# A change to a kernel

A Trainium2 kernel in raw Bass. Each change is traced through the code before it is run; then its result is given, and at the end why.

## The inputs

From the reference program:

~~~python
kernel_name = 'mk_gnn_preln_d4_gnn_r8_a6dd3f'
~~~

The reference program's inputs, by name, type and shape:

~~~text
x: float32 [6250, 64]
src: int32 [200000]
dst: int32 [200000]
edge_attr_16: float32 [200000, 16]
edge_attr_32: float32 [200000, 32]
L0_gnn_W_msg: float32 [2, 144, 128]
L0_gnn_b_msg: float32 [2, 128]
L0_gnn_W_ih: float32 [2, 192, 128]
L0_gnn_W_hh: float32 [2, 192, 64]
L0_gnn_b_ih: float32 [2, 192]
L0_gnn_b_hh: float32 [2, 192]
L1_gnn_W1: float32 [64, 128]
L1_gnn_b1: float32 [128]
L1_gnn_W2: float32 [128, 64]
L1_gnn_b2: float32 [64]
L2_gnn_W_l: float32 [64, 64]
L2_gnn_b_l: float32 [64]
L2_gnn_W_r: float32 [64, 64]
L2_gnn_W_e: float32 [16, 64]
L2_gnn_b_e: float32 [64]
L3_gnn_W1: float32 [64, 160]
L3_gnn_b1: float32 [64]
L3_gnn_W2: float32 [64, 64]
L3_gnn_b2: float32 [64]
L3_gnn_w_ih: float32 [192, 64]
L3_gnn_w_hh: float32 [192, 64]
L3_gnn_b_ih: float32 [192]
L3_gnn_b_hh: float32 [192]
~~~

## The kernel

This version passes the check below. Parts that the changes do not touch are left out, as marked.

~~~python
import concourse.bass as bass
from concourse import mybir
from contextlib import ExitStack
P = 128
N = 6250
E = 200000
H = 64
F16, F32 = 16, 32
NT = -(-N // P)
TB = 4
NB = -(-NT // TB)
NTP = NB * TB
CH = -(-E // P)
CHE = CH + 12
CHP = 13 * P
PAD_DST = 8191
GC = 6
TH = 3
GMAX = (CH + GC) * 171 >> 10
NG = -(-CH // GC)
RING = 8
AHEAD = 4
DEEP = 4
PAD_C = NG * GC
NV = NG - 1 + NT
VW = 316
VB = VW // 4 - 1
GL = NG + 3
FAR = 4096.0
SC = 6
SMAX = -(-(CH + 1) // (2 * SC))
RAW = 2 * 2 * SC
RBG = 4
RBLK = RBG * RAW
RBMAX = -(-SMAX // RBG)
EPS = 1e-5
DW = 8
WT = P // DW
NW = NT * WT
WL = 16
WK = 7
WP = NW // WK
WC = NT * DW
GW = 3
GF = 4
GS = GF + 2
WARM = 16
NTQ = (NT + 3) // 4
CHB = CH + 5
DENSE = 4
ONES_F = 0x42600000
SHIFTED_F = 0x42000000
GWMAX = -(-(CH + GW) // GW)
TC = NT * P
E16W = F16 + 1
HX = H + 2 + E16W
SCALE = 8.0
BIG_BITS = 0x40404040
# ... lines 59 to 65 left out
ALU = mybir.AluOpType
ACT = mybir.ActivationFunctionType
AX = mybir.AxisListType.X
ds = bass.ds
def gnn(nc, D, out):
    with ExitStack() as ctx:
        def sb(name, shape, dt=f32):
            return ctx.enter_context(nc.sbuf_tensor(name, shape, dt))
        def ps(name, shape):
            return ctx.enter_context(nc.psum_tensor(name, shape, f32))
        def sem(name):
            return ctx.enter_context(nc.semaphore(name))
# ... lines 78 to 80 left out
        def part(width):
            used[0] += width
            assert used[0] <= CHE * E16W
            return arena[:, used[0] - width:used[0]]
        def part3(n, f):
            return part(n * f).rearrange("p (n f) -> p n f", f=f)
# ... lines 87 to 107 left out
        rcnt = sb("rcnt", [P, NTP])
        has = sb("has", [P, NTP])
        src_i = sb("src_i", [P, CHP], i32)
        dst_s = sb("dst_s", [P, CHP], i16)
# ... lines 112 to 120 left out
        pcol_i = sb("pcol_i", [P, 1], i32)
        pcol = sb("pcol", [P, 1])
        tbase = sb("tbase", [P, NTP])
        ident = sb("ident", [P, P])
        ident_h = sb("ident_h", [P, P], bf16)
        ones_c = sb("ones_c", [P, 1])
        zrow_h = sb("zrow_h", [1, WC], bf16)
        W = {k: sb("sb_" + k, list(a.shape)) for k, a in D.items() if k[0] == "w"}
# ... lines 129 to 137 left out
        VR = 4
# ... lines 139 to 167 left out
        def build_part(width):
            bp[0] += width
            assert bp[0] <= CHE * E16W
            return arena[:, bp[0] - width:bp[0]]
# ... lines 172 to 178 left out
        HI = GW * WC // 4
# ... lines 180 to 205 left out
        def late_part(width):
            lp[0] += width
            assert lp[0] <= 2 * CHP
            return late[:, lp[0] - width:lp[0]]
        def late_part3(n, f):
            return late_part(n * f).rearrange("p (n f) -> p n f", f=f)
        def parts3(a):
            return a.bitcast(bf16).rearrange("p (n f) -> p n f", f=3 * H)
# ... lines 214 to 217 left out
        def edge_part(width):
            edge_used[0] += width
            assert edge_used[0] <= 3 * CHP
            return scr[:, edge_used[0] - width:edge_used[0]]
        grow = edge_part(RING * GC * H).rearrange("p (r n f) -> p r n f", r=RING, f=H)
        msg_w = auxT_w[:, 0:DEEP * GC * 3 * H]
        msg = msg_w.rearrange("p (q n k f) -> p q n k f", q=DEEP, k=3, f=H)
        msg_h = msg_w.bitcast(bf16).rearrange("p (q n k f w) -> p q n k f w", q=DEEP, k=3, f=H, w=2)[:, :, :, :, :, 1]
        net_used = [0]
        def net_part():
            net_used[0] += DEEP * GC * P // 2
            assert net_used[0] <= TC
            return arena[:, net_used[0] - DEEP * GC * P // 2:net_used[0]]
        masks = net_part().bitcast(bf16).rearrange("p (q d j) -> p q d j", q=DEEP, j=GC)
        onehotT = net_part().bitcast(bf16).rearrange("p (q e) -> p q e", q=DEEP)
        dst_rows = net_part().bitcast(bf16).rearrange("p (q e) -> p q e", q=DEEP)
        e32t = net_part()[0:2 * F32, :].rearrange("p (q e) -> p q e", q=DEEP)
        drel = sb("drel", [P, 4, GC], i16)
        gath_w = late_part(GC * 3 * H // 2)
        gath = parts3(gath_w)
        qblk = gath_w[:, 0:TB * H].rearrange("p (n f) -> p n f", f=H)
        qsp = hsp[1]
        hstage = late_part3(TB, HX)
        hT = late_part(TB * P)[0:HX, :]
        uT_odd = aT
        hT_odd = late[0:HX, 0:TB * P]
        rz = late_part3(TB, 2 * H)
        rest0 = late_part3(TB, H)
        rest1 = late_part3(TB, H)
        ps_front = ps("ps_front", [P, 3, 512])
        ps_back = ps("ps_back", [P, 3, 512])
        ps_zz = ps_front[:, 0:2, :]
        ps_t = ps_front[:, 2, :]
        ps_a = ps_back[:, 0, :]
        ps_m = ps_back[:, 1, :]
        ps_acc = ps_back[:, 2, :]
        ps_z = [ps_zz[:, 0, :], ps_zz[:, 1, :]]
        ps_g_odd = ps_zz[:, :, :].rearrange("p b (c f) -> p (b c) f", f=256)
        ps_g = ps("ps_g", [P, TB, 256])
        ps_d = ps_g[:, :, :].rearrange("p (b c) f -> p b (c f)", b=2)
        ps_pq = ps_acc[:, :].rearrange("p (n f) -> p n f", f=2 * H)
        edge_z = [z[:, :, 0:2 * 3 * H].rearrange("p b (c k f) -> p b c k f", c=2, k=3) for z in (ps_front, ps_back)]
        bank_w = [ps_z[0], ps_z[1], ps_t, ps_a]
        bank_c = [ps_t, ps_a, ps_m]
        table = nc.dram_tensor("table", (NT * P, 3 * H), bf16).ap()
        ptable = nc.dram_tensor("ptable", (NT * P, H), f32).ap()
        a_dram = nc.dram_tensor("a_dram", (NT, P, TC // 4), f32).ap()
        low_dram = nc.dram_tensor("low_dram", (CHP * P,), bf16).ap()
        s_x = sem("s_x")
        s_load = sem("s_load")
        s_cst = sem("s_cst")
        s_cum = sem("s_cum")
        s_rel = sem("s_rel")
        s_relf = sem("s_relf")
        s_ones = sem("s_ones")
        s_cumd = sem("s_cumd")
        s_mm = sem("s_mm")
        s_dst = sem("s_dst")
        s_edge = sem("s_edge")
        s_zero = sem("s_zero")
        s_bnd = sem("s_bnd")
        s_bndf = sem("s_bndf")
        s_tab = sem("s_tab")
        s_wsem = sem("s_wsem")
        s_keys = sem("s_keys")
        s_woh = [sem(f"s_woh{i}") for i in range(GS)]
        s_win = sem("s_win")
        s_winf = [sem(f"s_winf{i}") for i in range(GF)]
        s_at = [sem("s_at0"), sem("s_at1")]
        s_ast = [sem("s_ast0"), sem("s_ast1")]
        s_atf = [sem("s_atf0"), sem("s_atf1")]
        s_build = sem("s_build")
        s_al = [sem(f"s_al{j}") for j in range(4)]
        s_alf = [sem(f"s_alf{j}") for j in range(4)]
        s_or = sem("s_or")
        s_d = sem("s_d")
        s_df = sem("s_df")
        s_sp1 = sem("s_sp1")
        s_sp2 = sem("s_sp2")
        s_hsp = sem("s_hsp")
        s_flag1 = sem("s_flag1")
        s_flag = sem("s_flag")
        s_v = sem("s_v")
        s_pool = sem("s_pool")
        s_sq = sem("s_sq")
        s_sqd = sem("s_sqd")
        s_oh = sem("s_oh")
        s_ohT = sem("s_ohT")
        s_seg = [sem(f"s_seg{b}") for b in range(TH)]
        s_e16 = sem("s_e16")
# ... lines 308 to 322 left out
        s_accf = sem("s_accf")
        s_et = [sem(f"s_et{q}") for q in range(DEEP)]
        s_db = [sem(f"s_db{q}") for q in range(DEEP)]
        s_sg = sem("s_sg")
        s_done = sem("s_done")
# ... lines 328 to 363 left out
        def upper(a):
            return a.bitcast(bf16).rearrange("p n (f w) -> p n f w", w=2)[:, :, :, 1]
        def bc(ap2, n):
            return ap2.unsqueeze(2).broadcast_to([ap2.shape[0], ap2.shape[1], n])
        def first_chunk(eng, lo, g, size=GC, last=CH + GC - 1):
            return nc.s_assert_within(eng.snap(lo + g * size), 0, last, skip_runtime_bounds_check_because=
                                      "the last group starts at or below this chunk")
        def visits(eng, block, first, last):
            lim = [(0, PAD_C), (0, PAD_C), (0, NT - 1), (0, NT - 1), (1, NG), (0, PAD_C)]
            _, vals = nc.values_load_multi_w_load_instructions(
                visit_tab[0:1, ds(block, 1), first:last, :].rearrange("o b a w -> o (b a w)"), engines=[eng.engine],
                min_val=0, max_val=PAD_C, skip_runtime_bounds_check_because="groups, chunks and tiles of the visits")
            vals = [nc.s_assert_within(r, *lim[first + k // 4], skip_runtime_bounds_check_because="the counts bound it")
                    for k, r in enumerate(vals)]
            return [vals[m::4] for m in range(4)]
        def all_visits(eng, first, last, visit):
            for n, regs in enumerate(visits(eng, 0, first, last)):
                visit(n, n, *regs)
            with eng.Fori(1, NV // 4 - 1) as i:
                for m, regs in enumerate(visits(eng, i, first, last)):
                    visit(None, m, *regs)
            for n0 in (NV // 4 * 4 - 4, NV // 4 * 4):
                for m, regs in enumerate(visits(eng, n0 // 4, first, last)):
                    if n0 + m < NV:
                        visit(n0 + m, m, *regs)
        def load_runs(eng, words, lims):
            _, vals = nc.values_load_multi_w_load_instructions(
                words, engines=[eng.engine], min_val=0, max_val=CH,
                skip_runtime_bounds_check_because="chunk numbers and counts")
            return [nc.s_assert_within(r, 0, lims[k // (len(vals) // len(lims))],
                                       skip_runtime_bounds_check_because="the search bounds it")
                    for k, r in enumerate(vals)]
        def load_range(eng, t, which=(0, 1)):
            lim = [(0, CH - 1), (1, GMAX), (0, NT * GMAX), (1, SMAX), (1, RBMAX), (1, RBG), (0, CH - 1), (1, RBMAX)]
            k0, k1 = which[0], which[-1] + 1
            _, vals = nc.values_load_multi_w_load_instructions(
                tile_tab[0:1, ds(t, 1), k0:k1].rearrange("o w a -> o (w a)"), engines=[eng.engine],
                min_val=0, max_val=NT * GMAX, skip_runtime_bounds_check_because="chunk numbers and counts")
            return [nc.s_assert_within(vals[k - k0], *lim[k], skip_runtime_bounds_check_because="the search bounds it")
                    for k in which]
# ... lines 404 to 408 left out
        SPLIT = [(0, 13), (13, 26), (26, 39), (39, NT)]
        PT_B = 8
        PT_SPLIT = [(0, PT_B * TB), (PT_B * TB, NT)]
        block = ctx.enter_context(nc.Block())
        @block.sync
        def _(sp):
# ... lines 415 to 422 left out
            def store(t, b):
                sp.wait_ge(s_at[b], 1)
                sp.sem_inc(s_at[b], -1)
                sp.dma_start(a_dram[ds(t, 1), :, :].rearrange("o p c -> p (o c)"), amat_w[b]).then_inc(s_ast[b], 16)
            def stored(b):
                sp.wait_ge(s_ast[b], 16)
                sp.sem_inc(s_ast[b], -16)
                sp.sem_inc(s_atf[b], 1)
# ... lines 431 to 439 left out
            def load_tile(t, b):
                sp.wait_ge(s_alf[b], 1)
                sp.sem_inc(s_alf[b], -1)
                sp.dma_start(amat_w[b], a_dram[ds(t, 1), :, :].rearrange("o p c -> p (o c)")).then_inc(s_al[b], 16)
            def dense():
                with sp.Fori(0, NT // 4) as i:
                    for b in range(4):
                        load_tile(i * 4 + b, b)
                load_tile(NT - 1, 0)
            def write_table(k):
                sp.dma_start(table.rearrange("(t p) f -> p t f", p=P), hsp[k % 2][:, :, :]).then_inc(s_tw, 16)
                sp.wait_ge(s_tw, 16)
                sp.sem_inc(s_tw, -16)
                sp.sem_inc(s_twd, 1)
# ... lines 454 to 478 left out
            def group(g, r, landed):
                if isinstance(g, int) and not AHEAD <= g < NG - RING + AHEAD:
                    pass
                else:
                    done = sp.value_load(group_tab[0:1, ds(g - AHEAD, 1)], min_val=1, max_val=NV)
                    sp.wait_ge(s_done, done)
                    sp.sem_inc(s_free, 1)
                sp.wait_ge(s_row[r], landed)
                sp.sem_inc(s_land, 1)
# ... lines 488 to 500 left out
        def _(pool):
# ... lines 502 to 524 left out
            pool.memset(zrow_h[:, :], 0.0)
            pool.memset(ones_c[:, :], 1.0).then_inc(s_ones, 1)
            pool.memset(flag[:, :], 0)
            pool.memset(aux[:, :, :], 0.0)
# ... lines 529 to 532 left out
            def residues(pair):
                for b, c in pair:
                    features = e16a[:, ds(c, SC), :]
                    pool.wait_ge(s_e3f, 1)
                    pool.sem_inc(s_e3f, -1)
                    pool.tensor_tensor(eparts[:, b, 1, :, :], features, upper(features), ALU.subtract).then_inc(s_pool, 1)
                for b, c in pair:
                    pool.wait_ge(s_pool, 1)
                    pool.sem_inc(s_pool, -1)
                    pool.tensor_tensor(eparts[:, b, 2, :, :], eparts[:, b, 1, :, :], eparts_h[:, b, 1, :, :],
                                       ALU.subtract).then_inc(s_e3, 1)
            with pool.Fori(0, NV // 4) as i:
                four = [(m, c) for m, (c,) in enumerate(visits(pool, i, 0, 1))]
                residues(four[0:2])
                residues(four[2:4])
            residues([(m, c) for m, (c,) in enumerate(visits(pool, NV // 4, 0, 1))][0:NV % 4])
            pool.wait_ge(s_last, 1)
            pool.sem_inc(s_last, -1)
# ... lines 551 to 575 left out
            def after(ins):
                ins.then_inc(s_pool, 1)
                pool.wait_ge(s_pool, 1)
                pool.sem_inc(s_pool, -1)
            def split_block(parts, n):
                pool.wait_ge(s_hb, 1)
                pool.sem_inc(s_hb, -1)
                r0, r1 = rest0[:, 0:n, :], rest1[:, 0:n, :]
                after(pool.tensor_copy(r0, qblk[:, 0:n, :]))
                pool.sem_inc(s_qf, 1)
                after(pool.tensor_copy(parts[:, :, 0:H], r0))
                after(pool.tensor_tensor(r1, r0, parts[:, :, 0:H], ALU.subtract))
                after(pool.tensor_copy(parts[:, :, H:2 * H], r1))
                after(pool.tensor_tensor(r0, r1, parts[:, :, H:2 * H], ALU.subtract))
                after(pool.tensor_copy(parts[:, :, 2 * H:3 * H], r0))
            def split_blocks(k):
                to = hsp[(k + 1) % 2]
                with pool.Fori(0, NB - 1) as b:
                    split_block(to[:, ds(b * TB, TB), :], TB)
                t = (NB - 1) * TB
                split_block(to[:, t:NT, :], NT - t)
                pool.sem_inc(s_hsp, 1)
                if k < 4:
                    pool.sem_inc(s_hrdy, 1)
# ... lines 600 to 614 left out
        def _(act):
            def norm():
                act.wait_ge(s_sq, 1)
                act.sem_inc(s_sq, -1)
                act.activation(pair[:, :, 0:H], pair[:, :, H:], ACT.Square).then_inc(s_sqd, 1)
                act.wait_ge(s_sq, 1)
                act.sem_inc(s_sq, -1)
                act.activation(rstd[:, :], rstd[:, :], ACT.Sqrt).then_inc(s_sqd, 1)
            def copy_uT(to=uT):
                act.wait_ge(s_tp, 1)
                act.sem_inc(s_tp, -1)
                act.sem_inc(s_stgf, 1)
                act.copy(to[:, :], ps_t[:, :]).then_inc(s_uT, 1)
            def copy_hT(to=hT):
                act.copy(to[:, :], ps_m[0:HX, :]).then_inc(s_hT, 1)
            def gates(g):
                act.wait_ge(s_gt, 1)
                act.sem_inc(s_gt, -1)
                act.wait_ge(s_rzf, 1)
                act.sem_inc(s_rzf, -1)
                act.activation(rz[:, :, :], g[:, :, H:3 * H], ACT.Sigmoid).then_inc(s_rz, 1)
                act.wait_ge(s_cd, 1)
                act.sem_inc(s_cd, -1)
                act.activation(cand[:, :, :], cand[:, :, :], ACT.Tanh).then_inc(s_th, 1)
            def gru():
                act.preload_act_table(ACT.Sigmoid)
                def turned(odd):
                    copy_uT(uT_odd if odd else uT)
                    copy_hT(hT_odd if odd else hT)
                def block(odd, more=True):
                    gates(ps_g_odd if odd else ps_g)
                    if more:
                        turned(odd)
                turned(False)
                turned(True)
                with act.Fori(0, NB // 2 - 1):
                    block(False)
                    block(True)
                block(False)
                block(True, False)
                block(False, False)
            def split(parts, rows, rest, scale=1.0):
                for i in range(len(SPLIT)):
                    t0, t1 = SPLIT[i]
                    if i == 0:
                        act.wait_ge(s_sp1, 1)
                        act.sem_inc(s_sp1, -1)
                    act.activation(parts[:, t0:t1, 0:H], rows[:, t0:t1, :], ACT.Copy, scale=scale).then_inc(s_sp2, 1)
                for p in (1, 2):
                    for t0, t1 in SPLIT:
# ... lines 665 to 672 left out
            def relative(c, t, m):
                act.wait_ge(s_relf, 1)
                act.sem_inc(s_relf, -1)
                act.activation(drel[:, m, :], dst_s[:, ds(c, GC)], ACT.Identity, bias=tbase[:, ds(t, 1)]).then_inc(s_rel, 1)
            def features(n, m, c, c2, t2):
                act.wait_ge(s_e1f, 1)
                act.sem_inc(s_e1f, -1)
                act.copy(eparts[:, m, 0, :, :], e16a[:, ds(c, SC), :]).then_inc(s_e1, 1)
                if n is None or n + 2 < NV:
                    relative(c2, t2, (m + 2) % 4)
            t1 = act.value_load(visit_tab[0:1, 0:1, 3, 3:4].rearrange("o b w -> o (b w)"), min_val=0, max_val=NT - 1)
# ... lines 684 to 696 left out
            def all_keys(t, b):
                return act.activation(keys[:, b * CHP:(b + 1) * CHP, :], bc(lokey, 2), ACT.Identity,
                                      bias=neg_base[:, t:t + 1])
            def tile_keys(before, b):
                lo, n = load_range(act, before, (6, 7))
                with act.Fori(0, n) as g:
                    c = first_chunk(act, lo, g, RBG * 2 * SC, CH - 1)
                    act.activation(keys[:, ds(c + b * CHP, RBG * 2 * SC), :], bc(lokey[:, ds(c, RBG * 2 * SC)], 2),
                                   ACT.Identity, bias=neg_base[:, ds(before + 1, 1)])
                act.drain().then_inc(s_keys, 1)
            def build_tile(b):
                act.wait_ge(s_atf[b], 1)
                act.sem_inc(s_atf[b], -1)
                for w in range(WT):
                    act.wait_ge(s_win, 1)
                    act.sem_inc(s_win, -1)
                    act.sem_inc(s_woh[w % GF], 1)
                    act.activation(amat[b][:, :, w * DW:(w + 1) * DW],
                                   bank_w[w % GF][:, 0:WC].rearrange("p (s d) -> p s d", d=DW), ACT.Copy,
                                   scale=1.0 / SCALE, saturate=False).then_inc(s_winf[w % GF], 1)
                act.drain().then_inc(s_at[b], 1)
            act.wait_ge(s_build, 1)
# ... lines 719 to 739 left out
            def product(op):
                act.wait_ge(s_a, 1)
                act.sem_inc(s_a, -1)
                op().then_inc(s_aT, 1)
            def root():
                act.preload_act_table(ACT.Sqrt)
                act.wait_ge(s_sq, 1)
                act.sem_inc(s_sq, -1)
                act.activation(rstd4[:, :], rstd4[:, :], ACT.Sqrt).then_inc(s_sqd, 1)
# ... lines 749 to 751 left out
            gates(ps_g)
            act.sem_inc(s_gtf, 1)
            with act.Fori(1, NB):
                copy_uT()
                copy_hT()
                root()
                act.preload_act_table(ACT.Sigmoid)
                gates(ps_g)
                act.sem_inc(s_gtf, 1)
            root()
            with act.Fori(0, NB):
                copy_uT()
                product(lambda: act.activation(aT[:, :], ps_a[:, :], ACT.Relu, bias=W["w_b1c"][:, 0:1]))
            act.preload_act_table(ACT.Sqrt)
            with act.Fori(0, NB):
                root()
            def late_hT():
                act.wait_ge(s_tp, 1)
                act.sem_inc(s_tp, -1)
                copy_hT()
            def mean_block(after):
                copy_uT()
                product(lambda: act.copy(aT[0:H, :], ps_a[0:H, :]))
                after()
                root()
            mean_block(lambda: None)
            with act.Fori(1, NB):
                mean_block(late_hT)
            late_hT()
            def edge_rows(c, m):
                act.dma_start(dst_rows[:, m, :], low_dram[ds(c * P, GC * P)].partition_broadcast(P)).then_inc(s_db[m], 16)
                act.dma_start(e32t[:, m, :], D["e32g"][ds(c * (P * F32), GC * P * F32)].rearrange(
                    "(k e) -> k e", k=2 * F32)).then_inc(s_et[m], 16)
            def visit(n, m, c):
                act.wait_ge(s_y, 1)
                act.sem_inc(s_y, -1)
                act.activation(msg[:, m, :, 0, :], msg[:, m, :, 2, :], ACT.Relu).then_inc(s_r1, 1)
                if n is None or n + DEEP < NV:
                    edge_rows(c, m)
            for m, (c,) in enumerate(visits(act, 0, 0, 1)):
                edge_rows(c, m)
            all_visits(act, 5, 6, visit)
            gru()
        @block.tensor
        def _(pe):
            def zero_acc(stop):
                return pe.matmul(ps_acc[:, 0:3 * H], zrow_h[0:1, 0:P], zrow_h[0:1, 0:3 * H], start=not stop, stop=stop)
            def spread(k):
                total = pe.value_load(tile_tab[0:1, NT:NT + 1, 2], min_val=0, max_val=NT * GMAX)
                first = pe.snap(total * k * big)
                with pe.Fori(0, NT) as t:
                    (ng,) = load_range(pe, t, (1,))
                    before = pe.value_load(tile_tab[0:1, ds(t, 1), 2:3].rearrange("o w a -> o (w a)"), min_val=0, max_val=NT * GMAX)
                    pe.wait_ge(s_accf, 1)
                    pe.sem_inc(s_accf, -1)
                    zero_acc(False)
                    def add(g):
                        landed = pe.snap((first + before + g + 1) * 16)
                        for b in range(TH):
                            pe.wait_ge(s_oh, 1)
                            pe.sem_inc(s_oh, -1)
                            for j in (2 * b, 2 * b + 1):
                                pe.wait_ge(s_g[j], landed)
                                m = pe.matmul(ps_acc[:, 0:3 * H], onehot[:, j, :], gath[:, j, :], start=False, stop=False)
                            m.then_inc(s_seg[b], 1)
                            pe.drain().then_inc(s_gf[b], 1)
                    with pe.Fori(0, ng) as g:
                        add(g)
                    zero_acc(True).then_inc(s_acc, 1)
            def edge_net():
                def new(t, m):
                    z = (ps_front, ps_back)[m % 2]
                    pe.wait_ge(s_ohT, 1)
                    pe.sem_inc(s_ohT, -1)
                    for j in range(GC):
                        pe.matmul(z[:, j // 2, j % 2 * 3 * H:(j % 2 + 1) * 3 * H], onehotT[:, m, j * P:(j + 1) * P],
                                  qsp[:, ds(t, 1), :], start=j % 2 == 0, stop=False)
                    for b in range(TH):
                        last = pe.matmul(edge_z[m % 2][:, b, :, 0, :], e32t[:, m, b * P:(b + 1) * P],
                                         W["w_e3"][:, :].rearrange("p (c f) -> p c f", f=H), start=False, stop=True)
                    last.then_inc(s_z, 1)
                def seg(m):
                    pe.wait_ge(s_rl, 1)
                    pe.sem_inc(s_rl, -1)
                    for j in range(GC):
                        last = pe.matmul(ps_d[:, m % 2, 0:3 * H], masks[:, m, :, j], msg_h[:, m, j, :, :],
                                         start=j == 0, stop=j == GC - 1)
                    last.then_inc(s_sg, 1)
                def visit(n, m, t):
                    if n is None or n + 2 < NV:
                        new(t, (m + 2) % DEEP)
                    seg(m)
                new(0, 0)
# ... lines 845 to 847 left out
            def front(u, hh):
                pe.wait_ge(s_stg, 1)
                pe.sem_inc(s_stg, -1)
                if u:
                    for j in range(TB):
                        last = pe.transpose(ps_t[:, j * P:(j + 1) * P], stage[:, j, :], ident[:, :])
                if hh:
                    for j in range(TB):
                        last = pe.transpose(ps_m[0:HX, j * P:(j + 1) * P], hstage[:, j, :], ident[:, :])
                last.then_inc(s_tp, 1)
            def turned():
                pe.wait_ge(s_uT, 1)
                pe.sem_inc(s_uT, -1)
                pe.wait_ge(s_hT, 1)
                pe.sem_inc(s_hT, -1)
            def gate_products(k, odd=False):
                g, u, hh = (ps_g_odd, uT_odd, hT_odd) if odd else (ps_g, uT, hT)
                for j in range(TB):
                    col = slice(j * P, (j + 1) * P)
                    pe.matmul(g[:, j, :], hh[:, col], W[f"w_h{k}"][:, :], start=True, stop=False)
                    last = pe.matmul(g[:, j, 0:3 * H], u[:, col], W[f"w_i{k}"][:, :], start=False, stop=True)
                last.then_inc(s_gt, 1)
            def gru(k):
                def block(odd, more=True):
                    gate_products(k, odd)
                    for i in range(WARM):
                        pe.matmul(ps_a[:, 0:P], ident_h[:, :], ident_h[:, :], start=True, stop=True)
                    turned()
                    if more:
                        front(True, True)
                front(True, True)
                turned()
                front(True, True)
                with pe.Fori(0, NB // 2 - 1):
                    block(False)
                    block(True)
                block(False)
                block(True, False)
                gate_products(k)
            def tile(k, b):
                pe.wait_ge(s_al[b], 16)
                pe.sem_inc(s_al[b], -16)
                pe.wait_ge(s_df, 1)
                pe.sem_inc(s_df, -1)
                for i in range(NT):
                    last = pe.matmul(ps_z[b % 2][:, 0:3 * H], amat[b][:, i, :], hsp[k % 2][:, i, :],
                                     start=(i == 0), stop=(i == NT - 1))
                last.then_inc(s_d, 1)
            def dense(k):
                with pe.Fori(0, NT // 4):
                    for b in range(4):
                        tile(k, b)
                tile(k, 0)
            def late_rows():
                pe.wait_ge(s_hst, 1)
                pe.sem_inc(s_hst, -1)
                for j in range(TB):
                    last = pe.transpose(ps_m[0:HX, j * P:(j + 1) * P], hstage[:, j, :], ident[:, :])
                last.then_inc(s_tp, 1)
            def late_products():
                pe.wait_ge(s_hT, 1)
                pe.sem_inc(s_hT, -1)
                pe.wait_ge(s_accf, 1)
                pe.sem_inc(s_accf, -1)
                for j in range(TB):
                    last = pe.matmul(ps_pq[:, j, :], hT[0:H + 2, j * P:(j + 1) * P], W["w_pq"][:, :], start=True, stop=True)
                last.then_inc(s_pq, 1)
            def layer(k, first=None, second=None, hh=None, pq=False):
                def turn():
                    front(True, hh is not None)
                def product(b):
                    pe.wait_ge(s_uT, 1)
                    pe.sem_inc(s_uT, -1)
                    first(b).then_inc(s_a, 1)
                def gates():
                    if hh is None:
                        pe.wait_ge(s_aT, 1)
                        pe.sem_inc(s_aT, -1)
                    else:
                        turned()
                    pe.wait_ge(s_gtf, 1)
                    pe.sem_inc(s_gtf, -1)
                    if hh is None:
                        for j in range(TB):
                            last = second(j, slice(j * P, (j + 1) * P))
# ... lines 933 to 935 left out
                def block(b, late, tiles=(None, None, None)):
                    if tiles[0] is not None:
                        tile(k, tiles[0])
                    turn()
                    if tiles[1] is not None:
                        tile(k, tiles[1])
                    if hh is not None:
                        gates()
                    else:
                        product(b)
                    if late:
                        late_rows()
                    if tiles[2] is not None:
                        tile(k, tiles[2])
                    if late:
                        late_products()
                    if hh is None:
                        gates()
                pe.wait_ge(s_hsp, 1)
# ... lines 955 to 984 left out
                        def product(u, j, **flags):
                            return pe.matmul(bank_w[i][:, 0:WC], oh_lo[u][:, j, :], oh_hi[u][:, j, :],
                                             **{"start": False, "stop": False, **flags})
# ... lines 988 to 1014 left out
            for k in range(3):
                m = pe.matmul(ps_acc[:, k:k + 1], rowg[:, k, 0:P].rearrange("o p -> o p"), ones_c[0:1, 0:1], start=True, stop=True)
            m.then_inc(s_cols, 1)
            pe.wait_ge(s_ge, 1)
# ... lines 1019 to 1025 left out
            def feature_sums(m):
                pe.wait_ge(s_e1, 1)
                pe.sem_inc(s_e1, -1)
                pe.wait_ge(s_e3, 1)
                pe.sem_inc(s_e3, -1)
                pe.wait_ge(s_oh, 1)
                pe.sem_inc(s_oh, -1)
                for j in range(SC):
                    last = pe.matmul(bank_w[m][:, 0:3 * E16W], otile[:, m, :, j], eparts_h[:, m, :, j, :],
                                     start=j == 0, stop=j == SC - 1)
                last.then_inc(s_st, 1)
            with pe.Fori(0, NV // 4):
                for m in range(4):
                    feature_sums(m)
            for m in range(NV % 4):
                feature_sums(m)
            pe.wait_ge(s_cum, 1)
# ... lines 1043 to 1075 left out
            pe.sem_inc(s_or, -1)
            pe.matmul(ps_m[0:1, 0:1], ones_c[:, :], lohi[:, 7:8], start=True, stop=True).then_inc(s_flag1, 1)
            pe.wait_ge(s_flag, 1)
            pe.sem_inc(s_flag, -1)
# ... lines 1080 to 1092 left out
            def mean(b):
                pe.matmul(ps_a[:, :], W["w_l"][:, :], uT[:, :], start=True, stop=False)
                return pe.matmul(ps_a[:, :], W["w_le"][:, :], auxT[:, ds(b * (TB * P), TB * P)], start=False, stop=True)
# ... lines 1096 to 1101 left out
        def _(v):
            def link(ins):
                ins.then_inc(s_v, 1)
                v.wait_ge(s_v, 1)
                v.sem_inc(s_v, -1)
            def block_of(buf, b):
                return buf[:, ds(b * TB, TB), :]
# ... lines 1109 to 1132 left out
                link(v.tensor_scalar(rstd4[:, :], rstd4[:, :], 1.0 / H, EPS, ALU.mult, ALU.add))
                v.reciprocal(rstd4[:, :], rstd4[:, :]).then_inc(s_sq, 1)
                v.wait_ge(s_sqd, 1)
                v.sem_inc(s_sqd, -1)
                link(v.scalar_tensor_tensor(out=block_of(h, b), in0=cand[:, :, :], scalar=0.0,
                                            in1=bc(rstd4[:, :], H), op0=ALU.max, op1=ALU.mult))
            def make_onehots(c, b):
                v.wait_ge(s_seg[b], 1)
                v.sem_inc(s_seg[b], -1)
                v.tensor_tensor(onehot[:, 2 * b:2 * b + 2, :], bc(dst_s[:, ds(c + 2 * b, 2)], P),
                                itile[:, :].unsqueeze(1).broadcast_to([P, 2, P]), ALU.is_equal).then_inc(s_oh, 1)
            def tile_sum(t):
                v.wait_ge(s_acc, 1)
                v.sem_inc(s_acc, -1)
                link(v.tensor_reduce(pair[:, ds(t, 1), 0:H],
                                     ps_acc[:, 0:3 * H].rearrange("p (k f) -> p f k", k=3), AX, ALU.add))
                v.sem_inc(s_accf, 1)
            def spread():
                with v.Fori(0, NT) as t:
                    lo, ng = load_range(v, t)
                    link(v.tensor_scalar(itile[:, :], iota_h[:, 0:P], tbase[:, ds(t, 1)], None, ALU.subtract))
                    with v.Fori(0, ng) as g:
                        c = first_chunk(v, lo, g)
                        for b in range(TH):
                            make_onehots(c, b)
                    tile_sum(t)
                link(v.tensor_scalar(pair[:, 0:NT, 0:H], pair[:, 0:NT, 0:H], 1.0 / SCALE, None, ALU.mult))
            def edge_net():
                def mask(m, n2):
                    return v.tensor_tensor(masks[:, m, :, :], drel[:, n2, :].unsqueeze(1).broadcast_to([P, P, GC]),
                                           itiles[:, :, :], ALU.is_equal)
                def relative(c, t, n2):
                    return v.tensor_scalar(drel[:, n2, :], dst_s[:, ds(c, GC)], tbase[:, ds(t, 1)], None, ALU.add)
                def turned(m):
                    v.wait_ge(s_db[m], 16)
                    v.sem_inc(s_db[m], -16)
                    v.wait_ge(s_et[m], 16)
                    v.sem_inc(s_et[m], -16)
                    v.tensor_scalar(onehotT[:, m, :], dst_rows[:, m, :], pcol[:, 0:1], None, ALU.is_equal).then_inc(s_ohT, 1)
                def summed(m):
                    v.wait_ge(s_sg, 1)
                    v.sem_inc(s_sg, -1)
                    return v.tensor_reduce(red[:, m % 2, :], ps_d[:, m % 2, 0:3 * H].rearrange("p (k f) -> p f k", k=3),
                                           AX, ALU.add)
                def total(t, m):
                    sums = pair[:, ds(t, 1), 0:H].rearrange("p t f -> p (t f)")
                    return v.tensor_tensor(sums, sums, red[:, m % 2, :], ALU.add)
                def visit(n, m, c2, t2, before, g1):
                    def has(k):
                        return n is None or 0 <= n + k < NV
                    q = nc.s_assert_within(v.snap((g1 + (RING - 1)) % RING), 0, RING - 1,
                                           skip_runtime_bounds_check_because="the remainder of a group's number")
                    v.wait_ge(s_z, 1)
                    v.sem_inc(s_z, -1)
                    v.wait_ge(s_land, v.snap(g1 & 511))
                    z = edge_z[m % 2]
                    sums = msg[:, m, :, 2, :].rearrange("p (b c) f -> p b c f", c=2)
                    def add(k, other):
                        return v.tensor_tensor(sums, z[:, :, :, k, :], other, ALU.add)
                    def linked(links):
                        v.wait_ge(s_v, links)
                        v.sem_inc(s_v, -links)
                    links = 1 if has(-3) else 0
                    add(0, grow[:, ds(q, 1), :, :].rearrange("p r (b c) f -> p (r b) c f", c=2)).then_inc(s_v, 1)
                    if has(1):
                        mask((m + 1) % DEEP, (m + 1) % 2)
                    linked(1 + links)
                    add(1, sums).then_inc(s_v, 1)
                    links = 0
                    if has(2):
                        relative(c2, t2, m % 2).then_inc(s_v, 1)
                        links += 1
                    linked(1 + links)
                    add(2, sums).then_inc(s_y, 1)
                    if has(2):
                        turned((m + 2) % DEEP)
                    v.wait_ge(s_r1, 1)
                    v.sem_inc(s_r1, -1)
                    v.sem_inc(s_done, 1)
                    v.tensor_tensor(msg[:, m, :, 1, :], msg[:, m, :, 0, :], msg_h[:, m, :, 0, :], ALU.subtract).then_inc(s_v, 1)
                    links = 1
                    if has(-2):
                        summed(m).then_inc(s_v, 1)
                        links += 1
                    linked(links)
                    v.tensor_tensor(msg[:, m, :, 2, :], msg[:, m, :, 1, :], msg_h[:, m, :, 1, :], ALU.subtract).then_inc(s_rl, 1)
                    if has(-2):
                        total(before, m).then_inc(s_v, 1)
                v.memset(pair[:, :, 0:H], 0.0)
                t1 = v.value_load(visit_tab[0:1, 0:1, 3, 3:4].rearrange("o b w -> o (b w)"), min_val=0, max_val=NT - 1)
                c1 = v.value_load(visit_tab[0:1, 0:1, 3, 0:1].rearrange("o b w -> o (b w)"), min_val=0, max_val=PAD_C)
                link(v.tensor_copy(drel[:, 0, :], dst_s[:, 0:GC]))
                mask(0, 0)
                link(relative(c1, t1, 1))
                for m in range(2):
                    turned(m)
                all_visits(v, 1, 5, visit)
                v.wait_ge(s_v, 1)
                v.sem_inc(s_v, -1)
                for k in (NV - 2, NV - 1):
                    before = visits(v, (k + 2) // 4, 1, 5)[(k + 2) % 4][2]
                    link(summed(k))
                    link(total(before, k))
            def put_rows(b):
                link(v.tensor_copy(hstage[:, :, 0:H], block_of(h, b)))
                v.tensor_copy(hstage[:, :, H + 2:HX], block_of(aux_s, b)).then_inc(s_stg, 1)
            def to_split(b):
                v.wait_ge(s_qf, 1)
                v.sem_inc(s_qf, -1)
                v.tensor_scalar(qblk, block_of(h, b), SCALE, None, ALU.mult).then_inc(s_hb, 1)
            def candidates(g=ps_g):
                v.wait_ge(s_rz, 1)
                v.sem_inc(s_rz, -1)
                link(v.tensor_tensor(cand[:, :, :], rz[:, :, 0:H], g[:, :, 3 * H:], ALU.mult))
                v.tensor_tensor(cand[:, :, :], cand[:, :, :], g[:, :, 0:H], ALU.add).then_inc(s_cd, 1)
            def mixed(b):
                v.wait_ge(s_th, 1)
                v.sem_inc(s_th, -1)
                link(v.tensor_tensor(dif[:, :, :], block_of(h, b), cand[:, :, :], ALU.subtract))
                link(v.tensor_tensor(dif[:, :, :], dif[:, :, :], rz[:, :, H:], ALU.mult))
                v.sem_inc(s_rzf, 1)
            def add_to_x(b):
                link(v.tensor_tensor(dif[:, :, :], dif[:, :, :], cand[:, :, :], ALU.add))
                link(v.tensor_tensor(block_of(x, b), block_of(x, b), dif[:, :, :], ALU.add))
            def gru(k):
                def put(b):
                    link(v.tensor_copy(stage[:, :, :], block_of(pair, b)))
                    put_rows(b)
                def stage_free():
                    v.wait_ge(s_stgf, 1)
                    v.sem_inc(s_stgf, -1)
                def block(b, odd, more=True):
                    if more:
                        stage_free()
                        put(b + 2)
                    candidates(ps_g_odd if odd else ps_g)
                    mixed(b)
                    if k == 0:
                        link(v.tensor_tensor(block_of(h, b), dif[:, :, :], cand[:, :, :], ALU.add))
                        to_split(b)
                    else:
                        add_to_x(b)
                put(0)
                stage_free()
                put(1)
                with v.Fori(0, NB // 2 - 1) as i:
                    block(i * 2, False)
                    block(i * 2 + 1, True)
                block(NB - 3, False)
                block(NB - 2, True, False)
                block(NB - 1, False, False)
                stage_free()
            def layer(staged, update, early=None, phases=True, pq=None):
                def stage_free():
                    if phases:
                        v.wait_ge(s_stgf, 1)
                        v.sem_inc(s_stgf, -1)
                def red(j):
                    v.wait_ge(s_d, 1)
                    v.sem_inc(s_d, -1)
                    v.sem_inc(s_alf[j], 1)
                    link(v.tensor_reduce(stage[:, j, 0:H], ps_z[j % 2][:, 0:3 * H].rearrange("p (k f) -> p f k", k=3),
                                         AX, ALU.add))
                    v.sem_inc(s_df, 1)
                def from_pair(b):
                    link(v.tensor_copy(stage[:, :, 0:H], pair[:, ds(b * TB, TB), 0:H]))
                def step(b, late):
                    stage_free()
                    for j in range(TB - 1):
                        red(j)
                    if late:
                        pq(b - 2)
                    if early:
                        early()
                    red(TB - 1)
                    staged(b)
                    update(b - 1)
# ... lines 1310 to 1356 left out
                if pq:
                    pq(NB - 1)
                    v.sem_inc(s_pt, 1)
            def split(parts, rows, rest, scale=1.0):
                v.sem_inc(s_sp1, 1)
                for t0, t1 in SPLIT:
                    v.wait_ge(s_sp2, 1)
                    v.sem_inc(s_sp2, -1)
                    v.scalar_tensor_tensor(out=rest[:, t0:t1, :], in0=rows[:, t0:t1, :], scalar=scale,
                                           in1=parts[:, t0:t1, 0:H], op0=ALU.mult, op1=ALU.subtract).then_inc(s_sp1, 1)
                for t0, t1 in SPLIT:
# ... lines 1368 to 1378 left out
                def field(k, b0=0, b1=VB):
                    return visit_tab[:, b0:b1, k, :]
                def at(row, first, b0=0, b1=VB):
                    return row[:, first + 4 * b0:first + 4 * b1].rearrange("o (b w) -> o b w", w=4)
# ... lines 1383 to 1393 left out
            def low_rows():
                v.wait_ge(s_dl, 16)
                link(v.tensor_scalar(low_i, low_i, P - 1, None, ALU.bitwise_and))
                link(v.tensor_copy(low_b, low_i))
                v.sem_inc(s_low, 1)
                link(v.memset(hstage[:, :, H:H + 2], 1.0))
# ... lines 1400 to 1402 left out
                def tile(t, b):
                    v.wait_ge(s_d, 1)
                    v.sem_inc(s_d, -1)
                    link(v.tensor_tensor(ored, ored, amat[b].rearrange("p s d -> p (s d)").bitcast(i32),
                                         ALU.bitwise_or))
                    v.sem_inc(s_alf[b], 1)
                    link(v.tensor_reduce(pair[:, ds(t, 1), 0:H],
                                         ps_z[b % 2][:, 0:3 * H].rearrange("p (k f) -> p f k", k=3), AX, ALU.add))
                    v.sem_inc(s_df, 1)
# ... lines 1412 to 1415 left out
            def build_tile(t, dense=False):
# ... lines 1417 to 1419 left out
                for k in range(WT):
# ... lines 1421 to 1424 left out
                    def group(c, u):
                        v.wait_ge(s_woh[u], 1)
                        v.sem_inc(s_woh[u], -1)
                        v.tensor_tensor(oh_lo[u].rearrange("p j (s a) -> p j s a", a=2),
                                        iota_w[:, k, :, :].unsqueeze(1).broadcast_to([P, GW, P // 2, 2]),
                                        keys[:, ds(c + at, GW), :].unsqueeze(2).broadcast_to([P, GW, P // 2, 2]),
                                        ALU.is_equal)
                        v.tensor_tensor(oh_hi_i[u],
                                        src_hot[:, ds(c, GW), :].unsqueeze(3).broadcast_to([P, GW, NT, 2]),
                                        dst_word[:, ds(c, GW), :].unsqueeze(2).broadcast_to([P, GW, NT, 2]),
                                        ALU.mult).then_inc(s_wsem, 1)
# ... lines 1436 to 1458 left out
            v.tensor_scalar(neg_base[:, :], cidx[:, 0:NTP], float(-WT * P), float(WT * P), ALU.mult, ALU.add)
            v.tensor_copy(pcol[:, :], pcol_i[:, :])
            link(v.tensor_copy(itiles[:, :, :], bc(cidx[:, 0:P], SC)))
            v.tensor_scalar(itiles[:, :, :], itiles[:, :, :], -1.0, None, ALU.add)
# ... lines 1463 to 1499 left out
            def sixths(to, of):
                link(v.tensor_scalar(rowf[:, 2, :], of, float(-(-(1 << 14) // GC)), None, ALU.mult))
                link(v.tensor_copy(rowi[:, 2, :], rowf[:, 2, :]))
                link(v.tensor_scalar(rowi[:, 3, :], rowi[:, 2, :], 14, None, ALU.arith_shift_right))
                link(v.tensor_copy(to, rowi[:, 3, :]))
# ... lines 1505 to 1534 left out
            def feature_sums():
                def summed(t, m):
                    sums = sums3[:, ds(t, 1), :].rearrange("p t f -> p (t f)")
                    return v.tensor_tensor(sums, sums, bank_w[m][:, 0:3 * E16W], ALU.add)
                def multiplied():
                    v.wait_ge(s_st, 1)
                    v.sem_inc(s_st, -1)
                    v.sem_inc(s_e3f, 1)
                    v.sem_inc(s_e1f, 1)
                def linked(links):
                    v.wait_ge(s_v, links)
                    v.sem_inc(s_v, -links)
                def visit(n, m, before):
                    if n is None or n >= 3:
                        linked(1)
                        if n is None or n + 3 < NV:
                            v.sem_inc(s_relf, 3 if n == 3 else 1)
                    v.wait_ge(s_rel, 1)
                    v.sem_inc(s_rel, -1)
                    v.tensor_tensor(otile[:, m, :, :], drel[:, m, :].unsqueeze(1).broadcast_to([P, P, GC]),
                                    itiles[:, :, :], ALU.is_equal).then_inc(s_oh, 1)
                    if n is None or n >= 2:
                        multiplied()
                        summed(before, (m + 2) % 4).then_inc(s_v, 1)
# ... lines 1559 to 1638 left out
            def gru_staged(b):
                link(v.tensor_tensor(stage[:, :, H:], block_of(h, b), bc(deg[:, ds(b * TB, TB)], H), ALU.mult))
                put_rows(b)
            def gru_update(b):
                mixed(b)
                add_to_x(b)
                norm_block(b)
                link(v.tensor_tensor(block_of(h, b), block_of(h, b), bc(dinv[:, ds(b * TB, TB)], H), ALU.mult))
                to_split(b)
            layer(gru_staged, gru_update, early=candidates)
            def conv_sum(b):
                link(v.tensor_tensor(stage[:, :, 0:H], stage[:, :, 0:H], block_of(h, b), ALU.add))
                return v.tensor_tensor(stage[:, :, 0:H], stage[:, :, 0:H], bc(dinv[:, ds(b * TB, TB)], H), ALU.mult)
            def conv_staged(b):
                conv_sum(b).then_inc(s_stg, 1)
            def scaled(b):
                v.wait_ge(s_gt, 1)
                v.sem_inc(s_gt, -1)
                link(v.tensor_tensor(block_of(h, b), ps_g[:, :, 0:H], bc(dinv[:, ds(b * TB, TB)], H), ALU.mult))
                v.sem_inc(s_gtf, 1)
                to_split(b)
            layer(conv_staged, scaled)
            def conv_out(b):
                link(conv_sum(b))
                link(v.tensor_tensor(block_of(x, b), block_of(x, b), stage[:, :, 0:H], ALU.add))
                link(v.tensor_tensor(block_of(x, b), block_of(x, b),
                                     W["w_b2r"][:, :].unsqueeze(1).broadcast_to([P, TB, H]), ALU.add))
                norm_block(b)
                to_split(b)
            layer(conv_out, lambda b: None, phases=False)
            def mean_staged(b):
                link(v.tensor_copy(stage[:, :, H:], block_of(h, b)))
                v.tensor_tensor(stage[:, :, 0:H], stage[:, :, 0:H], bc(rcnt[:, ds(b * TB, TB)], H),
                                ALU.mult).then_inc(s_stg, 1)
            def added(b):
                v.wait_ge(s_gt, 1)
                v.sem_inc(s_gt, -1)
                link(v.tensor_tensor(block_of(x, b), block_of(x, b), ps_g[:, :, 0:H], ALU.add))
                v.sem_inc(s_gtf, 1)
                norm_block(b)
                v.tensor_copy(hstage[:, :, 0:H], block_of(h, b)).then_inc(s_hst, 1)
            def tables(b):
                v.wait_ge(s_pq, 1)
                v.sem_inc(s_pq, -1)
                v.wait_ge(s_qf, 1)
                v.sem_inc(s_qf, -1)
                link(v.tensor_copy(qblk, ps_pq[:, :, H:2 * H]))
                v.sem_inc(s_hb, 1)
                link(v.tensor_copy(pair[:, ds(b * TB, TB), H:], ps_pq[:, :, 0:H]))
                v.sem_inc(s_accf, 1)
# ... lines 1689 to 1692 left out
def kernel(**inputs):
# ... lines 1694 to 1696 left out
    I = {k: np.asarray(a) for k, a in inputs.items()}
    def edges(a, pad):
        full = np.full((CHP * P,) + a.shape[1:], pad, a.dtype)
        full[:E] = a
        return full
    def put(shape, *parts):
        full = np.zeros(shape, np.float32)
        for r, c, a in parts:
            full[r:r + a.shape[0], c:c + a.shape[1]] = a
        return full
# ... lines 1707 to 1711 left out
    A = {
# ... lines 1713 to 1719 left out
    def gates(k, w_ih, w_hh, b_ih, b_hh):
        wi, wh = w_ih.T, w_hh.T
        A[f"w_i{k}"] = put((P, 3 * H), (0, 0, wi[:, 2 * H:]), (0, H, wi[:, :2 * H]))
        A[f"w_h{k}"] = put((HX, 4 * H), (0, H, wh), (H, 0, b_ih[None, 2 * H:]), (H, H, b_ih[None, :2 * H]),
                           (H + 1, H, b_hh[None]))
# ... lines 1725 to 1741 left out
    A = {k: np.ascontiguousarray(a) for k, a in A.items()}
    nc = bacc.Bacc("TRN2", target_bir_lowering=False, num_devices=1)
    D = {k: nc.dram_tensor("in_" + k, a.shape, mybir.dt.from_np(a.dtype), kind="ExternalInput").ap()
         for k, a in A.items()}
    out = nc.dram_tensor("out_nm", (P, NTP * H), f32, kind="ExternalOutput").ap()
# ... lines 1747 to 1751 left out
~~~

## The check

Each version is built for the chip and then run in the instruction-level simulator with its race detector on. The run must end, and the outputs must be finite and agree with the reference within bounds. A version can fail by a data race, a semaphore race, a deadlock, NaN or inf, wrong values, a read of memory that it has not written, or a refusal by the build. The simulator fills memory that was never written with NaN and refuses most reads of bytes that still belong to an earlier tile.

## Change 1, to the kernel above

~~~diff
--- before.py
+++ after.py
@@ -267,6 +267,7 @@
         s_load = sem("s_load")
         s_cst = sem("s_cst")
         s_cum = sem("s_cum")
+        s_far = sem("s_far")
         s_rel = sem("s_rel")
         s_relf = sem("s_relf")
         s_ones = sem("s_ones")
@@ -782,7 +783,18 @@
                 act.dma_start(dst_rows[:, m, :], low_dram[ds(c * P, GC * P)].partition_broadcast(P)).then_inc(s_db[m], 16)
                 act.dma_start(e32t[:, m, :], D["e32g"][ds(c * (P * F32), GC * P * F32)].rearrange(
                     "(k e) -> k e", k=2 * F32)).then_inc(s_et[m], 16)
+            def turned(m):
+                act.wait_ge(s_db[m], 16)
+                act.sem_inc(s_db[m], -16)
+                act.wait_ge(s_et[m], 16)
+                act.sem_inc(s_et[m], -16)
+                act.activation(dst_rows[:, m, :], dst_rows[:, m, :], ACT.Abs, scale=-1.0, bias=pcol[:, 0:1]).then_inc(s_far, 1)
+                act.wait_ge(s_far, 1)
+                act.sem_inc(s_far, -1)
+                act.activation(onehotT[:, m, :], dst_rows[:, m, :], ACT.Relu, scale=-1.0, bias=ones_c[:, 0:1]).then_inc(s_ohT, 1)
             def visit(n, m, c):
+                if n is None or n + 2 < NV:
+                    turned((m + 2) % DEEP)
                 act.wait_ge(s_y, 1)
                 act.sem_inc(s_y, -1)
                 act.activation(msg[:, m, :, 0, :], msg[:, m, :, 2, :], ACT.Relu).then_inc(s_r1, 1)
@@ -790,6 +802,8 @@
                     edge_rows(c, m)
             for m, (c,) in enumerate(visits(act, 0, 0, 1)):
                 edge_rows(c, m)
+            for m in range(2):
+                turned(m)
             all_visits(act, 5, 6, visit)
             gru()
         @block.tensor
@@ -1163,12 +1177,6 @@
                                            itiles[:, :, :], ALU.is_equal)
                 def relative(c, t, n2):
                     return v.tensor_scalar(drel[:, n2, :], dst_s[:, ds(c, GC)], tbase[:, ds(t, 1)], None, ALU.add)
-                def turned(m):
-                    v.wait_ge(s_db[m], 16)
-                    v.sem_inc(s_db[m], -16)
-                    v.wait_ge(s_et[m], 16)
-                    v.sem_inc(s_et[m], -16)
-                    v.tensor_scalar(onehotT[:, m, :], dst_rows[:, m, :], pcol[:, 0:1], None, ALU.is_equal).then_inc(s_ohT, 1)
                 def summed(m):
                     v.wait_ge(s_sg, 1)
                     v.sem_inc(s_sg, -1)
@@ -1204,8 +1212,6 @@
                         links += 1
                     linked(1 + links)
                     add(2, sums).then_inc(s_y, 1)
-                    if has(2):
-                        turned((m + 2) % DEEP)
                     v.wait_ge(s_r1, 1)
                     v.sem_inc(s_r1, -1)
                     v.sem_inc(s_done, 1)
@@ -1224,8 +1230,6 @@
                 link(v.tensor_copy(drel[:, 0, :], dst_s[:, 0:GC]))
                 mask(0, 0)
                 link(relative(c1, t1, 1))
-                for m in range(2):
-                    turned(m)
                 all_visits(v, 1, 5, visit)
                 v.wait_ge(s_v, 1)
                 v.sem_inc(s_v, -1)
~~~

### Trace

1. Hunks in order.
 - New semaphore `s_far`.
 - ACT gains `turned(m)`: it waits on `s_db[m]` and `s_et[m]`, applies Abs to `dst_rows` in place, increments and waits on `s_far`, then applies Relu into `onehotT` with an increment of `s_ohT`.
 - ACT `visit` calls `turned((m+2)%DEEP)` first, for n+2 < NV.
 - ACT prologue calls `turned(0)` and `turned(1)` after the four `edge_rows`.
 - The vector engine loses the definition of `turned`, its call between `add(2)` and the `s_r1` wait, and its two prologue calls.

2. Values. The old line was `v.tensor_scalar(onehotT..., dst_rows..., pcol, is_equal)`. The new one computes a = |pcol - low|, then relu(1 - a). `low_rows` masks with P - 1, so low is an integer in 0..127, and pcol is the partition column. The difference is an integer of size at most 127, exact in bf16 with its 8 significant bits. Equal gives a = 0 and relu(1) = 1. Unequal gives a >= 1 and relu <= 0, so 0. Example: partition 5, low 5 gives 1; low 6 gives a = 1 and 0; low 127 gives a = 122 and 0. Padding 8191 masks to 127 and is handled as before. The formula equals the comparison.

3. Operand legality. Both activations are SBUF to SBUF on 128 partitions, bf16 tensors with [P,1] fp32 biases. ScalarE computes func(scale*in+bias) with pointer bias, and the Trainium skill's page "ScalarE: Activation LUTs" lists relu and abs as fillers in every table set. No table switch is forced between them and the Relu of `msg`, and the later `gru()` preloads Sigmoid itself. No PSUM is touched, so no bank question arises.

4. Bias sources. `v.tensor_copy(pcol[:, :], pcol_i[:, :])` runs in set-up and is followed by linked work and every later vector handshake with ACT. `pool.memset(ones_c[:, :], 1.0).then_inc(s_ones, 1)` is likewise far earlier, and pool is joined to the others through the feature phase (`s_e3` to PE, `s_st` to vector, then ACT). Both names are written before ACT reads them. No printed line rewrites either; `ones_c` is still the ones operand of later matmuls.

5. In-place pair. Could Relu read stale `dst_rows`? Abs has `.then_inc(s_far, 1)` and ACT waits for 1 before issuing Relu, then subtracts 1. Abs completion is what increments. Only ACT touches `s_far`, and it stands at 0 at each Abs. Closed.

6. Counts. CH = 1563, NG = 261, NT = 49, so NV = 309. `s_ohT` increments: 2 in the prologue, then visits 0..306 give 307, total 309. PE consumes one per `new`: groups 0 and 1 in its prologue (the second partly left out), and n+2 for n = 0..306. These are the same guard and number as the removed vector calls under `has(2)`. DMA increments: 4 prologue `edge_rows` plus visits 0..304 give 309 per kind. All are consumed, 16 at a time.

7. Deadlock question: ACT now waits on its own DMAs before `s_y`. At visit 0 it needs slot 2, issued in the prologue. At visit 2 it needs group 4 in slot 0, issued at the end of visit 0. At a middle visit n, group n+2 was issued at visit n-2. At visit 306, group 308 was issued at 304. Each DMA precedes its wait in program order. PE needs `s_ohT` for group n+2, which ACT produces before waiting on `s_y(n)`; `s_y(n)` needs `s_z(n)`, made from `onehotT` of two visits earlier. There is no cycle.

8. `onehotT` reuse. ACT visit n writes slot (n+2)%4, last read by PE `new` of group n-2. ACT has already passed `s_y(n-1)`, and the vector engine raised that after `s_z(n-1)`, which PE raises after `new(n-1)`, later than `new(n-2)` in an engine whose matmuls complete in program order. Trip n = 2: slot 0 is rewritten after `s_y(1)`, after `s_z(1)`, after `new(0)`. Closed.

9. `dst_rows` and `e32t` reuse. `edge_rows(c, m)` at visit n overwrites slot n%4, and the DMA queue by itself does not follow ACT's datapath. Is the Relu read of group n complete? Relu raises `s_ohT`, PE's `new(n)` waits on it and raises `s_z(n)`, the vector engine raises `s_y(n)`, and ACT waits on that before `edge_rows`. The same chain covers PE's read of `e32t`. PE's first read of landed `e32t` is after `s_ohT`, which follows ACT's `s_et[m]` wait. Closed.

10. Semaphore races. For a slot, the 16 are subtracted at visit n-2 and the next DMA is issued at visit n, so two DMAs never share a semaphore in flight. All ups of `s_ohT` come from ACT, all downs from PE. `s_y` never exceeds 1, because the vector engine waits on `s_r1` in the same visit.

11. First write into `onehotT`. It lies in `arena`, words 1536 to 3072 by the `net_part` order. The vector engine used to write it after its layer; ACT now may write it earlier, while `tables` of the last block may still run. Does an old arena reader remain? The `amat` layout is left out; such tiles would be read last by PE for tile 48. That matmul raises `s_d`, the vector engine reduces and stages, PE transposes and raises `s_tp`, and ACT's last `copy_uT` waits on it before the prologue. `tables` touches `qblk`, `pair` and `ps_pq`, in `late` or elsewhere. ACT's `edge_rows` into neighbouring arena words already start at this point. No conflict is visible.

12. Vector neighbours of the removed calls. `add(2)` signals `s_y`, and the next instruction reads `msg[..., 0]` only after `s_r1`. `relative` has its own `s_v` link, consumed by `linked(1 + links)` before `add(2)`. In the prologue `link(relative(...))` still orders `mask(0, 0)` and `drel`. `masks` slot n+1 was last read by seg(n-3), confirmed by `summed` at visit n-1. The removed waits guarded only `dst_rows` and `e32t`, both now covered on ACT.

13. One more semaphore and no buffer. The printed list is below the 256 on the core, of which some are reserved, though some declarations are left out.

14. Weighing. No fault is found. The riskiest new access is ACT's early write of `onehotT`, both in its first use of the arena and across slots. The `s_tp` wait in the last `copy_uT` closes the first, as far as the printed layout shows, and `act.wait_ge(s_y, 1)` of the preceding visit closes the second. The forecast is a pass, with some doubt left for the arena layout that is not printed.

Verdict before the run: it passes the check (chance of passing: 87 in 100).

### Result

The version failed with a data race.

~~~text
PsumBankConflict: PSUM bank conflict (core 0): PE WRITE(ps_back) and the earlier DVE READ(ps_back) both use PSUM bank 5, partitions 0-31, and nothing orders them: the earlier instruction is DVE instruction #3928 and engine PE is only synchronized with DVE instructions through #3927.
Prior Instruction I-19186 : DVE TensorCopy out=[dt.float32@arena_set+12480:[[26775, 128], [128, 4], [1, 64]]] in=[dt.float32@ps_back_set+1024:[[1536, 128], [128, 4], [1, 64]]]  update:S[s_v]++1
Current Instruction I-12878 :  PE Matmult out=[dt.float32@ps_back_set+1024:[[1536, 128], [1, 192]]] in=[dt.bfloat16@arena_set:R[PE_tmp_12872][[53550, 128], [1, 192]], dt.bfloat16@arena_set+4352:[[53550, 128], [1, 128]]] start_tensor_calc=True stop_tensor_calc=False tile_size=(128, 128) tile_position=(0, 0) 
~~~

## Trying a fix

PE, in `new`, starts bank 5, `z[:, 2, 0:192]` of `ps_back`. DVE #3928 reads that bank through `ps_pq` in the last `tables` copy to `pair`; PE is synchronized only through #3927, likely the `qblk` copy. The removed prologue `turned` calls raised `s_ohT` after both copies; ACT's calls wait on no vector work. The same slip is in `visit`: `new` of group n+2 rewrites the PSUM half that `add(0)` to `add(2)` read in visit n. `s_ohT` used to follow `add(2)`; now ACT raises it before waiting on `s_y`. PE's `seg(n-1)` proves only visit n-1. Both places need DVE ordered before `s_ohT`: a prologue handshake ahead of ACT's first turns, also ordering their arena writes, and a turn placed after `s_y`.

~~~diff
--- before.py
+++ after.py
@@ -269,4 +269,5 @@
         s_cum = sem("s_cum")
         s_far = sem("s_far")
+        s_netfree = sem("s_netfree")
         s_rel = sem("s_rel")
         s_relf = sem("s_relf")
@@ -794,13 +795,15 @@
                 act.activation(onehotT[:, m, :], dst_rows[:, m, :], ACT.Relu, scale=-1.0, bias=ones_c[:, 0:1]).then_inc(s_ohT, 1)
             def visit(n, m, c):
-                if n is None or n + 2 < NV:
-                    turned((m + 2) % DEEP)
                 act.wait_ge(s_y, 1)
                 act.sem_inc(s_y, -1)
                 act.activation(msg[:, m, :, 0, :], msg[:, m, :, 2, :], ACT.Relu).then_inc(s_r1, 1)
+                if n is None or n + 2 < NV:
+                    turned((m + 2) % DEEP)
                 if n is None or n + DEEP < NV:
                     edge_rows(c, m)
             for m, (c,) in enumerate(visits(act, 0, 0, 1)):
                 edge_rows(c, m)
+            act.wait_ge(s_netfree, 1)
+            act.sem_inc(s_netfree, -1)
             for m in range(2):
                 turned(m)
@@ -1231,4 +1234,5 @@
                 mask(0, 0)
                 link(relative(c1, t1, 1))
+                v.sem_inc(s_netfree, 1)
                 all_visits(v, 1, 5, visit)
                 v.wait_ge(s_v, 1)
~~~

`link` completes the last `tables` copy before `s_netfree` rises, and ACT passes that order to PE through `s_ohT`. In the loop, `s_y` follows `add(2)`, so `new` of group n+2 cannot overwrite sums still being read. The vector prologue needs nothing from ACT's turns, and each turn needs DMAs issued two visits earlier, so no cycle appears. The new semaphore rises and falls once. Left-out prologue lines and ACT's numerical results remain the main risks. Chance of passing: 88 in 100.

The patched version passed the check.

The simulator reported no race with both hunks in place, and nothing was run on a chip; it tested neither hunk alone, so the need for the loop hunk rests on the code. The patch cures the fault and keeps the comparison on ACT. It gives up the overlap of `turned` with the wait for `s_y`. A wait in PE's prologue, before `new(0, 0)`, would also order the reported bank accesses, but it would not hold back ACT's first writes to `onehotT`; that variant was not run, and it rests on the left-out arena layout. "Each turn needs DMAs issued two visits earlier" is false for groups 0 to 3, issued in ACT's prologue.

## Why change 1 failed

The rule on banks is the Trainium skill's, on its page "PSUM — Partial Sum Buffer": a TensorE write and a VectorE read in one bank and quadrant at once raise `PSUM_COLLISION`. Before the change, the place of the vector engine's `s_ohT` increment, after `tables` and after `add(2)`, protected these banks. A chip is exposed to the collision, and to `ps_pq` being overwritten before it is read. Not run on a chip.

The trace in hindsight. Step 11 went wrong. It allowed that `tables` of the last block might still run, listed `ps_pq`, placed it "in `late` or elsewhere", and concluded "No conflict is visible". The line `ps_pq = ps_acc[:, :].rearrange(...)`, with `ps_acc = ps_back[:, 2, :]` and `z = (ps_front, ps_back)[m % 2]`, shows that `new` for group 1 writes that bank. Step 3's "No PSUM is touched" holds for ACT's operands only, and its "so no bank question arises" is false; the moved `s_ohT` also gated PE's PSUM writes.

Steps 7 and 8 checked `s_ohT` for deadlock and for reuse of `onehotT`, but not for what it lets PE overwrite in the loop. Step 12 looked at exactly these neighbours and found that "The removed waits guarded only `dst_rows` and `e32t`"; it left out what the place of the removed increment held back. Step 14 repeats the gap when it names the early write of `onehotT` as the riskiest access.

The second race is read from the code; no message reports it. The patched version closes it by calling `turned` after `act.wait_ge(s_y, 1)`.

To carry over. When the instruction that raises a semaphore moves to another engine, list everything its consumer reads or writes after the wait, PSUM aliases included, and check that the old engine's earlier conflicting accesses to that memory, and to the same PSUM bank and quadrant, are still ordered first, through the new producer or through another wait.
